# A change to a kernel

A Trainium2 kernel in raw Bass. Each change is traced through the code before it is run; then its result is given, and at the end why.

## The inputs

From the reference program:

~~~python
kernel_name = 'mk_gnn_preln_d1_gnn_r8_f48694'
_drawn_inputs = setup_inputs
def setup_inputs(seed: int=0):
    np.random.seed(seed)
    _w = jnp.asarray
    def _rec_inputs():
        import jax
        import jax.numpy as jnp
        _gk = jax.random.key(seed)
        x = -0.0003713 + 1 * jax.random.normal(jax.random.fold_in(_gk, 1), (12500, 128), jnp.float32)
        src = jax.random.randint(jax.random.fold_in(_gk, 2), (200000,), 0, 12500, jnp.int32)
        dst = jax.random.randint(jax.random.fold_in(_gk, 3), (200000,), 0, 12500, jnp.int32)
        _o = jnp.argsort(dst, stable=True)
        src = src[_o]
        dst = dst[_o]
        edge_attr_48 = -4.21973e-05 + 0.999841 * jax.random.normal(jax.random.fold_in(_gk, 11), (200000, 48), jnp.float32)
        return (x, src, dst, edge_attr_48)
    x, src, dst, edge_attr_48 = _rec_inputs()
    def _L0_gnn_setup():
        import jax, jax.numpy as jnp
        import numpy as np
        N_NODES = 12500
        N_EDGES = 200000
        NODE_DIM = 128
        EDGE_DIM = 48
        HID = 256
        OUT_DIM = 128
        IN_DIM = NODE_DIM + EDGE_DIM
        key = jax.random.key(seed)
        ks = jax.random.split(key, 10)
        def glorot(k, fan_in, fan_out):
            s = (6.0 / (fan_in + fan_out)) ** 0.5
            return jax.random.uniform(k, (fan_in, fan_out), jnp.float32, -s, s)
        return {'x': jax.random.normal(ks[0], (N_NODES, NODE_DIM), jnp.float32), 'edge_attr': jax.random.normal(ks[1], (N_EDGES, EDGE_DIM), jnp.float32), 'edge_index': jax.random.randint(ks[2], (2, N_EDGES), 0, N_NODES, jnp.int64), 'W1': glorot(ks[3], IN_DIM, HID), 'b1': jnp.zeros((HID,), jnp.float32), 'W2': glorot(ks[4], HID, HID), 'b2': jnp.zeros((HID,), jnp.float32), 'W3': glorot(ks[5], HID, OUT_DIM), 'b3': jnp.zeros((OUT_DIM,), jnp.float32)}
    _L0_gnn_all = _L0_gnn_setup()
    _L0_gnn_in = {k: v for k, v in _L0_gnn_all.items() if k in ('W1', 'b1', 'W2', 'b2', 'W3', 'b3')}
    del _L0_gnn_all
    return {'x': x, 'src': src, 'dst': dst, 'edge_attr_48': edge_attr_48, 'L0_gnn_W1': _L0_gnn_in['W1'], 'L0_gnn_b1': _L0_gnn_in['b1'], 'L0_gnn_W2': _L0_gnn_in['W2'], 'L0_gnn_b2': _L0_gnn_in['b2'], 'L0_gnn_W3': _L0_gnn_in['W3'], 'L0_gnn_b3': _L0_gnn_in['b3']}
def setup_inputs(seed=0):
    import zlib
    import numpy as np
    out = dict(_drawn_inputs(seed))
    spreads = {'L0_gnn_b1': (0.0, 0.273), 'L0_gnn_b2': (0.0, 0.1), 'L0_gnn_b3': (0.0, 0.1)}
    factors = {}
    for name, (base, spread) in spreads.items():
        noise = np.random.default_rng([zlib.crc32(name.encode()), seed]).standard_normal(out[name].shape)
        drawn = base * np.exp(spread * noise) if base else spread * noise
        out[name] = jnp.asarray(drawn.astype(out[name].dtype))
    for name, factor in factors.items():
        out[name] = (out[name] * factor).astype(out[name].dtype)
    return out
~~~

## The kernel

This version passes the check below. Parts that the changes do not touch are left out, as marked.

~~~python
from contextlib import ExitStack
import concourse.bass as bass
from concourse import mybir
ALU = mybir.AluOpType
ACT = mybir.ActivationFunctionType
AX = mybir.AxisListType
F32 = mybir.dt.float32
F32R = mybir.dt.float32r
I32 = mybir.dt.int32
def gnn_kernel(nc, x, dst, edge_attr, W1, b1, W2, b2, W3, b3, out):
    N, D = x.shape
    E, ED = edge_attr.shape
    HID = W1.shape[1]
    P = 128
    M = HID // P
    EPS = 1e-5
    PER = 4
    GROUP = P * PER
    NG = -(-E // GROUP)
    TAIL_P = (E - (NG - 1) * GROUP) // PER
    NPG = GROUP * N // E
    GPT = 14
    HALF = GPT // 2
    TILE = NPG * GPT
    TP = TILE // PER
    NT = -(-N // TILE)
    LAST_P = (N - (NT - 1) * TILE) // PER
    BANK = 512
    OVER = BANK - TILE
    WINDOW = 42
    REACH = (WINDOW - 1) / 2
    EARLY = 3
    SLACK = EARLY * NPG
    ROWS = 4
    FULL_ROWS = NG // P
    LAST_G = NG - FULL_ROWS * P
    FAR = float(1 << 20)
# ... lines 38 to 53 stand in the diff
            return g0, 0, HALF, HALF
        at = max(0, -g0)
        n = max(0, min(HALF, NG - g0))
        return g0 + at, at, n, min(n, max(at, NG - 1 - g0))
    def nodes_p(t):
        return LAST_P if isinstance(t, int) and t == NT - 1 else TP
    with ExitStack() as ctx:
        def sb(name, shape, dt=F32):
            return ctx.enter_context(nc.sbuf_tensor(name, shape, dt))
        def ps(name, shape, dt=F32):
            return ctx.enter_context(nc.psum_tensor(name, shape, dt))
        def sem(name):
            return ctx.enter_context(nc.semaphore(name))
# ... lines 67 to 78 left out
        ident = sb("ident", [P, P])
# ... lines 80 to 84 left out
        rel_rows = sb("rel_rows", [P, ROWS, GROUP])
        farthest = sb("farthest", [P, ROWS])
        centre_i = sb("centre_i", [P, ROWS], I32)
        first_i = sb("first_i", [P, ROWS], I32)
        g = {n: sb("g_" + n, [P, ROWS]) for n in (
# ... lines 90 to 108 stand in the diff
        rstd = sb("rstd", [P, 2, PER])
        nmr = sb("nmr", [P, 2, PER])
        xn = sb("xn", [P, 2, PER, D])
        resid = sb("resid", [P, 2, PER, D])
        hT_hi = sb("hT_hi", [D, TILE], F32R)
# ... lines 114 to 134 left out
        stage = ps("stage", [P, BANK])
        z = ps("z", [P, M, BANK])
        z3 = ps("z3", [P, PER, D])
# ... lines 138 to 143 stand in the diff
        s_const = sem("const_loaded")
        s_first = sem("first_dst_loaded")
# ... lines 146 to 148 left out
        s_pool_zero = sem("pool_zero")
        s_idx = sem("index_step")
        s_small0 = sem("first_offsets_placed")
        s_small0T = sem("first_offsets_transposed")
        s_off0 = sem("first_offsets_ready")
        s_small = sem("small_ready")
# ... lines 155 to 165 left out
        s_carry0 = sem("carry_zeroed")
        s_carry0_act = sem("carry_zeroed_by_act")
        s_edges = [sem(f"edges_loaded{k}") for k in range(4)]
        s_onehot = sem("onehot_ready")
# ... lines 170 to 177 stand in the diff
        s_agg_lo = sem("agg_lo_ready")
# ... lines 179 to 185 stand in the diff
        s_rstd = sem("rstd_ready")
        s_nmr = sem("minus_mean_rstd_ready")
        s_plain = sem("resid_without_b3")
# ... lines 189 to 204 left out
        def wait(eng, s, count):
            if isinstance(count, int) and count <= 0:
                return
# ... lines 208 to 219 stand in the diff
                any_invalid[0:1, 0:1], engines=[engine_type], min_val=0, max_val=NG,
                skip_runtime_bounds_check_because="it counts groups")
            with eng.If(flag):
# ... lines 223 to 230 stand in the diff
            d0 = FULL_ROWS * P * GROUP
            n = TAIL_P * PER
            last_rows = dst[d0:d0 + (LAST_G - 1) * GROUP].rearrange("(r e) -> r e", e=GROUP)
            def load_edges(i, parity, half):
                g0, at, n, full = groups_of(i, half)
                slot = 2 * parity + half
                wait(sp, s_summed, 2 * (i - 2) + half + 1)
                sp.dma_start(raw[:, slot, at:full].rearrange("p g j d -> p g (j d)"),
                             edge_attr[bass.ds(g0 * GROUP, (full - at) * GROUP), :].rearrange(
                                 "(g p j) d -> p g (j d)", p=P, j=PER)).then_inc(s_edges[slot], 16)
                if full < n:
# ... lines 242 to 253 stand in the diff
                to = out[bass.ds(t * TILE, np_ * PER), :].rearrange("(q p) d -> p q d", q=PER)
                for a, b in ([(0, TP)] if np_ == TP else [(0, 96), (96, np_)]):
                    sp.dma_start(to[a:b], out_t[a:b, parity]).then_inc(s_stored[parity], 16)
            sp.dma_start(first_i[:, 0:FULL_ROWS], rows[:, :, 0], allow_slow_non_contiguous=True).then_inc(s_first, 16)
            sp.dma_start(dst_rows[:, 0, :], rows[:, 0, :]).then_inc(s_dst0, 16)
# ... lines 259 to 263 left out
            sp.dma_start(dst_rows[:, 1:FULL_ROWS, :], rows[:, 1:FULL_ROWS, :]).then_inc(s_dst, 16)
            sp.dma_start(dst_rows[0:LAST_G - 1, FULL_ROWS, :], last_rows).then_inc(s_dst, 16)
# ... lines 266 to 272 left out
            sp.dma_start(w2_in, W2.rearrange("(m p) n -> p m n", p=P)).then_inc(s_weights, 16)
            sp.dma_start(w1x_in, W1[0:D, :]).then_inc(s_weights, 16)
            for a in (0, ROW2):
                sp.dma_start(w1e_in[a:a + ED, :], W1[D:D + ED, :]).then_inc(s_weights, 16)
            load_edges(1, 1, 1)
            sp.dma_start(b1c[:, :], b1.rearrange("(m p) -> p m", p=P), allow_slow_non_contiguous=True).then_inc(s_const, 16)
            sp.dma_start(b2c[:, :], b2.rearrange("(m p) -> p m", p=P), allow_slow_non_contiguous=True).then_inc(s_const, 16)
            sp.dma_start(b3r[:, :], b3.rearrange("(r n) -> r n", r=1).broadcast_to([P, D])).then_inc(s_const, 16)
            sp.dma_start(w3[:, :, :], W3.rearrange("(m p) n -> p m n", p=P)).then_inc(s_const, 16)
            load_x(1, 1)
# ... lines 283 to 288 stand in the diff
                                 edge_attr[bass.ds(gr * GROUP, rows * PER), :].rearrange(
                                     "(p j) d -> p (j d)", j=PER)).then_inc(s_gen_raw, 16)
                load(0, P)
                with sp.Fori(1, NG - 1) as gr:
                    sp.wait_ge(s_gen_sum, gr * NT)
                    load(gr, P)
# ... lines 295 to 308 stand in the diff
        WEIGHTS, CONSTS = 16 * 4, 16 * 4
        @block.gpsimd
        def _(pool):
            pool.iota(window_i[:, :], pattern=[[1, WINDOW]], base=0, channel_multiplier=0).then_inc(s_pool_const, 1)
            pool.iota(centre_i[:, :], pattern=[[NPG * P, ROWS]], base=0,
# ... lines 314 to 317 left out
            pool.affine_select(out=ident[:, :], in_=ones, compare_op=ALU.is_equal, fill=0.0, base=0,
                               pattern=[[-1, P]], channel_multiplier=1).then_inc(s_pool_const, 1)
            pool.memset(one[:, :], 1.0).then_inc(s_pool_const, 1)
            pool.memset(minus_half[:, :], -0.5).then_inc(s_pool_const, 1)
# ... lines 322 to 328 stand in the diff
                pool.wait_ge(s_eps, i + 1)
                wait(pool, s_xn, i - 1)
# ... lines 331 to 343 stand in the diff
            def clear_bank(k):
                act.activation(agg_ps[0:ED, k, :], zeros[0:ED, :].broadcast_to([ED, BANK]),
# ... lines 346 to 348 left out
            def clear_carry(k):
                a, b = ACT_ZEROS[k:k + 2]
                act.activation(agg_carry[:, a:b], zeros[0:ED, :].broadcast_to([ED, b - a]),
                               ACT.Copy).then_inc(s_carry0_act, 1)
            def rel_of(c):
                n = P if c < FULL_ROWS else LAST_G
                act.wait_ge(s_relT, c + 1)
                act.activation(rel[:, c * P:c * P + n, :], rows_turned(c).rearrange("p j r -> p r j"),
# ... lines 357 to 364 stand in the diff
            for k in range(2):
                clear_bank(k)
# ... lines 367 to 374 left out
                           ACT.Copy).then_inc(s_w_hi, 1)
            act.activation(w1x_hi[:, :], w1x_in, ACT.Copy).then_inc(s_w_hi, 1)
# ... lines 377 to 390 stand in the diff
                n = PER * nodes_p(t)
                act.wait_ge(s_tp, t + 1)
                wait(act, s_z1, M * t)
                act.activation(hT_hi[:, 0:n], tp[:, 0:n], ACT.Relu).then_inc(s_hT, 1)
            def split_agg(t):
                n = PER * nodes_p(t)
                act.wait_ge(s_agg, t + 1)
                wait(act, s_z1, M * t)
                act.activation(agg_hilo[0:ED, 0:n], agg[:, 0:n], ACT.Copy).then_inc(s_agg_hi, 1)
            def seed_b3(t):
                np_ = nodes_p(t)
                act.wait_ge(s_begun, 1)
                wait(act, s_out, t)
                act.activation(z3[0:np_, :, :], b3r[0:np_, :].unsqueeze(1).broadcast_to([np_, PER, D]),
                               ACT.Copy).then_inc(s_seeded, 1)
            def activate2(t):
                n = PER * nodes_p(t)
                for m in range(M):
                    act.wait_ge(s_z2, M * t + m + 1)
                    wait(act, s_z3, t)
                    act.activation(h2[:, m, 0:n], z[:, m, 0:n], ACT.Silu,
                                   bias=b2c[:, m:m + 1]).then_inc(s_h2, 1)
                    if m == 0:
                        seed_b3(t)
            def activate1(t):
                n = PER * nodes_p(t)
                for m in range(M):
                    act.wait_ge(s_z1, M * t + m + 1)
                    wait(act, s_h1_lo, M * (t - 1) + m + 1)
                    act.activation(h1[:, m, 0:n], z[:, m, 0:n], ACT.Silu,
                                   bias=b1c[:, m:m + 1]).then_inc(s_h1, 1)
# ... lines 422 to 445 stand in the diff
            pipeline(act, step)
        @block.vector
        def _(dve):
# ... lines 449 to 457 left out
                 dve.tensor_copy(g["centre"][:, :], centre_i[:, :]))
# ... lines 459 to 465 left out
            link(dve.scalar_tensor_tensor(g["parity"][:, :], g["pair"][:, :], -2.0, g["tile"][:, :],
                                          ALU.mult, ALU.add))
# ... lines 468 to 477 left out
                 dve.tensor_tensor(g["drift"][:, :], g["base"][:, :], g["centre"][:, :], ALU.subtract),
# ... lines 479 to 488 left out
                 dve.scalar_tensor_tensor(g["before"][:, :], g["place"][:, :], 0.0, g["if_before"][:, :],
                                          ALU.is_lt, ALU.mult),
# ... lines 491 to 493 left out
            link(reduce_of(P, slice(0, 1)),
                 dve.tensor_tensor(g["moved2"][:, :], g["drift"][:, :], g["before"][:, :], ALU.add),
                 dve.scalar_tensor_tensor(g["ok2"][:, :], g["drift"][:, :], float(SLACK), g["ok1"][:, :],
                                          ALU.is_le, ALU.mult))
            link(dve.tensor_tensor(g["moved3"][:, :], g["moved2"][:, :], g["behind"][:, :], ALU.add),
                 dve.scalar_tensor_tensor(g["ok3"][:, :], g["base"][:, :], 0.0, g["ok2"][:, :],
# ... lines 500 to 517 stand in the diff
                for q in range(PER):
                    mv = dve.bn_aggr(meanvar[0:np_, parity, q, :], stats[0:np_, q, :])
                mv.then_inc(s_mv, 1)
                dve.wait_ge(s_mv, i + 1)
                wait(dve, s_rstd, i)
                dve.tensor_scalar(vareps[0:np_, :], meanvar[0:np_, parity, :, 1], EPS, None,
                                  ALU.add).then_inc(s_eps, 1)
            def shift_of_norm(i, parity):
                np_ = nodes_p(i)
                dve.wait_ge(s_rstd, i + 1)
                wait(dve, s_xn, i - 1)
                dve.scalar_tensor_tensor(nmr[0:np_, parity], meanvar[0:np_, parity, :, 0], -1.0,
                                         rstd[0:np_, parity], ALU.mult, ALU.mult).then_inc(s_nmr, 1)
            def onehot_of(i, parity, half):
                g0, at, n, _ = groups_of(i, half)
                slot, cols_n = 2 * parity + half, (n - at) * PER
                cols = rel[:, :, :].rearrange("p g j -> p (g j)")[:, bass.ds(g0 * PER, cols_n)]
                return dve.tensor_tensor(onehot[:, slot, at * PER:n * PER, :],
                                         window[:, :].unsqueeze(1).broadcast_to([P, cols_n, WINDOW]),
                                         cols.unsqueeze(2).broadcast_to([P, cols_n, WINDOW]), ALU.is_equal)
            def make_onehot(i, parity, half):
                wait(dve, s_summed, 2 * (i - 2) + half + 1)
# ... lines 540 to 546 stand in the diff
                        (w1x_lo[:, :], w1x_in, w1x_hi[:, :]),
# ... lines 548 to 561 stand in the diff
            offsets_into(1, 0, GPT, FULL0 - 1)
            offsets_into(FULL0, 0, REST0).then_inc(s_off0, 1)
            dve.wait_ge(s_rel, 1)
            make_onehot(0, 0, 0)
            make_onehot(0, 0, 1)
            dve.wait_ge(s_dst, 64)
            for c in range(1, ROWS):
                rows_of(c)
            dve.wait_ge(s_relrow, ROWS)
            link(reduce_of(P, slice(1, FULL_ROWS)), reduce_of(LAST_G, slice(FULL_ROWS, ROWS)))
# ... lines 572 to 578 stand in the diff
            load_stats(0, 0)
            dve.wait_ge(s_stats, 1)
            aggregate_stats(0, 0)
            make_onehot(1, 1, 1)
            shift_of_norm(0, 0)
# ... lines 584 to 589 left out
            dve.wait_ge(s_rel, ROWS)
# ... lines 591 to 594 left out
            def general_path():
# ... lines 596 to 600 left out
                def turn(rounds, into, shift, sign):
# ... lines 602 to 605 left out
                    dve.wait_ge(s_gen_relT, ROWS * (rounds + 1))
                    for c in range(ROWS):
                        r = P if c < FULL_ROWS else LAST_G
                        ins = dve.tensor_copy(into[:, c * P:c * P + r, :],
                                              rows_turned(c, gen_row_banks).rearrange("p j r -> p r j"))
                    step_of(ins)
                dve.wait_ge(s_relT, ROWS)
# ... lines 613 to 624 stand in the diff
                def group(gr):
                    dve.tensor_copy(gen_cols[:, :], gen_rel[:, bass.ds(gr, 1), :].rearrange(
                        "p g j -> p (g j)")).then_inc(s_gen_chain, 1)
                    with dve.Fori(0, NT) as n:
# ... lines 629 to 634 left out
                        into = agg_carry[0:ED, bass.ds(n * TILE, TILE)]
                        dve.tensor_tensor(into, z3[0:ED, :, :].rearrange("p q d -> p (q d)")[:, 0:TILE], into,
                                          ALU.add).then_inc(s_gen_chain, 1)
                        dve.wait_ge(s_gen_onehot, gr * NT + n + 1)
                        dve.tensor_scalar(gen_cols[:, :], gen_cols[:, :], -float(TILE), None,
                                          ALU.add).then_inc(s_gen_chain, 1)
                    dve.wait_ge(s_gen_chain, gr * (2 * NT + 1) + 2 * NT + 1 + before)
                with dve.Fori(0, NG) as gr:
                    group(gr)
# ... lines 644 to 650 stand in the diff
                wait(dve, s_agg_lo, t)
                dve.tensor_tensor(agg[:, 0:n], agg_ps[0:ED, parity, 0:n],
                                  agg_carry[:, bass.ds(t * TILE, n)], ALU.add).then_inc(s_agg, 1)
                if has(t, 0, NT - 1):
                    over = agg_carry[:, bass.ds((t + 1) * TILE, OVER)]
                    dve.tensor_tensor(over, agg_ps[0:ED, parity, TILE:BANK], over,
                                      ALU.add).then_inc(s_carried, 1)
# ... lines 658 to 662 left out
            def relu_lo(t):
                n = PER * nodes_p(t)
                dve.wait_ge(s_hT, t + 1)
                wait(dve, s_z1, M * t)
                dve.scalar_tensor_tensor(hT_lo[:, 0:n], tp[:, 0:n], 0.0, hT_hi[:, 0:n].bitcast(F32),
                                         ALU.max, ALU.subtract).then_inc(s_hT_lo, 1)
            def h1_lo_part(t, m):
                n = PER * nodes_p(t)
                dve.wait_ge(s_h1_hi, M * t + m + 1)
# ... lines 672 to 684 stand in the diff
                dve.wait_ge(s_z3, t + 1)
                dve.wait_ge(s_plain, t + 1)
# ... lines 687 to 721 stand in the diff
            pe.wait_ge(s_pool_const, 6)
            n_groups = [P] * FULL_ROWS + [LAST_G]
            def turn_rows(c):
                r = n_groups[c]
                pe.wait_ge(s_relrow, c + 1)
                for j in range(PER):
                    tr = pe.transpose(rows_turned(c)[:, j, :],
                                      rel_rows[0:r, c, :].rearrange("r (p j) -> r j p", j=PER)[:, j, :],
                                      ident[0:r, 0:r])
# ... lines 731 to 738 stand in the diff
            def general_path():
                pe.wait_ge(s_staged, 2)
                for rounds in range(2):
                    for c, r in enumerate(n_groups):
                        pe.wait_ge(s_gen_rows, ROWS * rounds + c + 1)
# ... lines 744 to 748 left out
                def group(gr, rows):
                    with pe.Fori(0, NT) as n:
                        pe.wait_ge(s_gen_raw, (gr + 1) * 16)
                        pe.wait_ge(s_gen_onehot, gr * NT + n + 1)
                        for j in range(PER):
                            mm = pe.matmul(z3[0:ED, :, :].rearrange("p q d -> p (q d)")[:, 0:TILE],
                                           gen_raw[0:rows, j, :], gen_onehot[0:rows, j, :],
                                           start=(j == 0), stop=(j == PER - 1))
                        mm.then_inc(s_gen_sum, 1)
# ... lines 758 to 760 left out
            def batch_of(b):
                if not isinstance(b, int):
                    return 0, GPT
                return (SHIFT if b == 0 else 0), min(GPT, NG + SHIFT - b * GPT)
# ... lines 765 to 771 stand in the diff
            banks = agg_ps[:, :, :].rearrange("p k n -> p (k n)")
            pe.wait_ge(s_clear, 2)
            def sum_tile(b, parity, offsets):
                first, last = batch_of(b)
                wait(pe, s_staged, b)
                wait(pe, s_clear, min(b + 1, NT) if isinstance(b, int) else b + 1)
                for k in range(first, last, 2):
                    for half in range(2):
                        if k <= half * HALF <= k + 1 or k == first and half == 0:
                            if half * HALF < last:
                                _, _, n, full = groups_of(b, half)
                                slot = 2 * parity + half
                                pe.wait_ge(s_edges[slot], 16 * slot_turn(b, parity) + (16 if full < n else 0))
                                pe.wait_ge(s_onehot, 2 * b + half + 1)
                    for j in range(PER):
                        for side in range(min(2, last - k)):
                            half, at = divmod(k + side, HALF)
                            rows = P if at < groups_of(b, half)[3] else TAIL_P
# ... lines 790 to 796 stand in the diff
                                mm = pe.matmul(stage[ROW2:ROW2 + ED, pair * WINDOW:(pair + 1) * WINDOW], edges, into,
                                               start=(k == first and j == 0), stop=True, skip_group_check=True,
                                               tile_position=(0, ROW2))
# ... lines 800 to 816 stand in the diff
                wait(pe, s_hT_lo, t)
                for q in range(PER):
                    tr = pe.transpose(tp[:, q * np_:(q + 1) * np_], xn[0:np_, parity, q, :],
                                      ident[0:np_, 0:np_])
                tr.then_inc(s_tp, 1)
            def layer1(t):
# ... lines 823 to 829 left out
                for m in range(M):
                    cols = slice(m * P, (m + 1) * P)
                    wait(pe, s_h2, M * (t - 1) + m + 1)
# ... lines 833 to 840 left out
            def layer2(t, b):
                n = PER * nodes_p(t)
                pe.wait_ge(s_h1, M * t + M)
                offsets = None
                for m in range(M):
                    if m > 0 and b is not None:
                        offsets = offsets_of(b)
# ... lines 848 to 852 left out
                    for k in range(M):
                        pe.wait_ge(s_h1_lo, M * t + k + 1)
                        mm = pe.matmul(z[:, m, 0:n], w2_hi[:, k, cols], h1_lo[:, k, 0:n],
                                       start=False, stop=(k == M - 1))
                    mm.then_inc(s_z2, 1)
                return offsets
            def layer3(t):
                np_ = nodes_p(t)
                pe.wait_ge(s_seeded, t + 1)
                pe.wait_ge(s_h2, M * t + M)
                for q in range(PER):
                    for k in range(M):
# ... lines 865 to 871 stand in the diff
                    offsets = offsets_of(i + 1)
                if has(i, 1, NT):
                    layer1(i - 1)
                if isinstance(i, int) and i == 1:
                    pe.matmul(z3[:, :, :], ident[:, :], ident[:, :].unsqueeze(1).broadcast_to([P, PER, P]),
                              start=True, stop=True).then_inc(s_begun, 1)
                if has(i, -1, NB):
                    sum_tile(i + 1, 1 - parity, offsets)
                if has(i, 2, NT):
# ... lines 881 to 901 stand in the diff
            pe.matmul(invalid_sum[:, 1:2], g["invalid"][0:LAST_G, FULL_ROWS:ROWS], one[0:LAST_G, :],
                      start=True, stop=True, skip_group_check=True).then_inc(s_smallT, 1)
# ... lines 904 to 910 stand in the diff
    import numpy as _np
# ... lines 912 to 924 left out
~~~

## The check

Each version is built for the chip and then run in the instruction-level simulator with its race detector on. The run must end, and the outputs must be finite and agree with the reference within bounds. A version can fail by a data race, a semaphore race, a deadlock, NaN or inf, wrong values, a read of memory that it has not written, or a refusal by the build. The simulator fills memory that was never written with NaN and refuses most reads of bytes that still belong to an earlier tile.

## Change 1, to the kernel above

~~~diff
--- before.py
+++ after.py
@@ -38,16 +38,17 @@
     ROW2 = 64
     MAGIC = 1.5 * 2.0 ** 23
     assert N * GROUP == NPG * E and E % PER == 0 and N % PER == 0
-    SLOT = 16
+    SLOT = 8
     PAIRS = GPT // 2
     STAGED = PAIRS * WINDOW
     SHIFT = EARLY + 1
     NB = NT + 1
     assert SHIFT % 2 == 0 and NG + SHIFT > NT * GPT and NG + SHIFT <= NT * GPT + HALF
     assert WINDOW <= OVER and FULL_ROWS == ROWS - 1
-    LOOP_FIRST, LOOP_END = 4, 22
+    LOOP_FIRST, LOOP_END, UNROLL = 4, 20, 4
+    XSLOTS = 4
     WARM0, WARM1 = 10, 6
-    STEPS = NT + 2
+    STEPS = NT + 3
     def groups_of(b, half):
         g0 = b * GPT - SHIFT + half * HALF
         if not isinstance(b, int):
@@ -90,19 +91,20 @@
             "base", "middle", "minus_middle", "centre", "tilet", "tile", "tile_half", "pair", "parity",
             "begin", "in_tile", "at_centre", "other", "if_before", "if_behind", "from_centre",
             "drift", "place", "before", "behind", "moved1", "moved2", "moved3", "ok1", "ok2", "ok3",
-            "valid", "invalid", "far", "chosen", "placed", "shift")}
+            "valid", "invalid", "far", "chosen", "placed", "shift", "kept", "node")}
         rel = sb("rel", [P, NG, PER])
-        offset_row = sb("offset_row", [1, NB * SLOT], I32)
+        even_row = sb("even_row", [1, NB * SLOT], I32)
+        odd_row = sb("odd_row", [1, NB * SLOT], I32)
         any_invalid = sb("any_invalid", [1, 1], I32)
         raw = sb("raw", [P, 4, HALF, PER, ED])
         onehot = sb("onehot", [P, 4, HALF * PER, WINDOW])
-        staged = sb("staged", [ROW2 + ED, 2, PAIRS, WINDOW])
+        staged = sb("staged", [ED, 2, PAIRS, WINDOW])
         agg_carry = sb("agg_carry", [ED, NT * TILE + OVER])
         POOL_ZEROS = 2 * TILE
         ACT_ZEROS = (POOL_ZEROS, 14 * TILE, 25 * TILE, NT * TILE + OVER)
         gen_onehot = onehot[:, 2:4].rearrange("p s e w -> p (s e w)")[:, 0:PER * TILE].rearrange(
             "p (j n) -> p j n", j=PER)
-        x_t = sb("x_t", [P, 2, PER, D])
+        x_t = sb("x_t", [P, XSLOTS, PER, D])
         stats = sb("stats", [P, PER, 6])
         meanvar = sb("meanvar", [P, 2, PER, 2])
         vareps = sb("vareps", [P, PER])
@@ -138,6 +140,8 @@
         row_banks = (z[:, 0, :], z[:, 1, :], z3[:, :, :].rearrange("p q d -> p (q d)"), tp)
         gen_row_banks = row_banks[0:FULL_ROWS] + (stage,)
         invalid_sum = z[0:1, 1, 500:502]
+        place_row = z3[0:1, :, :].rearrange("p q d -> p (q d)")
+        node_row = stage[0:1, :]
         def rows_turned(c, banks=row_banks):
             return banks[c][:, 0:PER * (P if c < FULL_ROWS else LAST_G)].rearrange("p (j r) -> p j r", j=PER)
         s_weights = sem("weights_loaded")
@@ -170,8 +174,7 @@
         s_summed = sem("half_summed")
         s_stage_clear = sem("stage_clear")
         s_staged = sem("sums_staged")
-        s_placed = sem("batch_placed")
-        s_closed = sem("bank_closed")
+        s_odd = sem("odd_group_added")
         s_clear = sem("bank_clear")
         s_agg = sem("agg_ready")
         s_agg_hi = sem("agg_hi_ready")
@@ -179,7 +182,7 @@
         s_w_hi = sem("weights_hi_ready")
         s_w_lo = sem("weights_lo_ready")
         s_carried = sem("overhang_carried")
-        s_x = [sem(f"x_loaded{k}") for k in range(2)]
+        s_x = [sem(f"x_loaded{k}") for k in range(XSLOTS)]
         s_stats = sem("stats_ready")
         s_mv = sem("meanvar_ready")
         s_eps = sem("vareps_ready")
@@ -208,12 +211,12 @@
             eng.wait_ge(s, count)
         def pipeline(eng, step):
             for i in range(1, LOOP_FIRST):
-                step(i, i % 2)
-            with eng.Fori(LOOP_FIRST, LOOP_END, 2) as i:
-                for u in range(2):
+                step(i, i % UNROLL)
+            with eng.Fori(LOOP_FIRST, LOOP_END, UNROLL) as i:
+                for u in range(UNROLL):
                     step(i + u, u)
             for i in range(LOOP_END, STEPS):
-                step(i, i % 2)
+                step(i, i % UNROLL)
         def where_invalid(eng, engine_type, body):
             eng.wait_ge(s_off, 1)
             _, (flag,) = nc.values_load_multi_w_load_instructions(
@@ -223,8 +226,14 @@
                 body()
         def has(i, lag, count):
             return not isinstance(i, int) or 0 <= i - lag < count
-        def slot_turn(i, parity):
-            return (i - parity) // 2 + 1
+        def slot_turn(i, slot, slots=2):
+            return (i - slot) // slots + 1
+        def odds_of(b):
+            if not isinstance(b, int):
+                return range(1, GPT, 2)
+            return range(SHIFT + 1 if b == 0 else 1, min(GPT, NG + SHIFT - b * GPT), 2)
+        def odds_added(b, n):
+            return n if isinstance(b, int) and b == 0 else b * HALF - SHIFT // 2 + n
         @block.sync
         def _(sp):
             rows = dst[0:FULL_ROWS * P * GROUP].rearrange("(c r e) -> r c e", r=P, e=GROUP)
@@ -242,12 +251,12 @@
                     sp.dma_start(raw[0:TAIL_P, slot, full].rearrange("p j d -> p (j d)"),
                                  edge_attr[E - TAIL_P * PER:E, :].rearrange(
                                      "(p j) d -> p (j d)", j=PER)).then_inc(s_edges[slot], 16)
-            def load_x(t, parity):
-                wait(sp, s_plain, t - 1)
+            def load_x(t, slot):
+                wait(sp, s_plain, t - XSLOTS + 1)
                 np_ = nodes_p(t)
                 of = x[bass.ds(t * TILE, np_ * PER), :].rearrange("(q p) d -> p q d", q=PER)
                 for a, b in ([(0, TP)] if np_ == TP else [(0, 96), (96, np_)]):
-                    sp.dma_start(x_t[a:b, parity], of[a:b]).then_inc(s_x[parity], 16)
+                    sp.dma_start(x_t[a:b, slot], of[a:b]).then_inc(s_x[slot], 16)
             def store(t, parity):
                 sp.wait_ge(s_out, t + 1)
                 np_ = nodes_p(t)
@@ -283,6 +292,8 @@
             for t in (2, 3):
                 for half in range(2):
                     load_edges(t, t % 2, half)
+                if t == 2:
+                    load_x(2, 2)
             def general_loads():
                 def load(gr, rows):
                     sp.dma_start(gen_raw[0:rows].rearrange("p j d -> p (j d)"),
@@ -295,14 +306,15 @@
                 sp.wait_ge(s_gen_sum, (NG - 1) * NT)
                 load(NG - 1, TAIL_P)
             where_invalid(sp, mybir.EngineType.SP, general_loads)
-            def step(i, parity):
-                if has(i, -1, NT):
-                    load_x(i + 1, 1 - parity)
+            def step(i, turn):
+                parity = turn % 2
+                if has(i, -2, NT):
+                    load_x(i + 2, (turn + 2) % XSLOTS)
                 for half in range(2):
                     if has(i, -3, NT) or has(i, -3, NB) and half == 0:
                         load_edges(i + 3, 1 - parity, half)
-                if has(i, 2, NT):
-                    store(i - 2, parity)
+                if has(i, 3, NT):
+                    store(i - 3, 1 - parity)
             pipeline(sp, step)
             sp.wait_ge(s_stored[0], 16 * (NT // 2))
             sp.wait_ge(s_stored[1], 16 * (NT // 2 + 1))
@@ -322,7 +334,6 @@
             pool.memset(agg_hilo[:, :].bitcast(F32), 0.0).then_inc(s_pool_zero, 1)
             pool.memset(w1e_hi[:, :].bitcast(F32), 0.0).then_inc(s_pool_zero, 1)
             pool.memset(w1e_lo[:, :].bitcast(F32), 0.0).then_inc(s_pool_zero, 1)
-            pool.memset(staged[0:ROW2].rearrange("d k g w -> d (k g w)"), 0.0).then_inc(s_pool_zero, 1)
             pool.memset(agg_carry[:, 0:POOL_ZEROS], 0.0).then_inc(s_carry0, 1)
             def rstd_of(i, parity):
                 np_ = nodes_p(i)
@@ -331,13 +342,49 @@
                 wait(pool, s_nmr, i - 1)
                 pool.tensor_tensor(rstd[0:np_, parity], vareps[0:np_, :], minus_half[0:np_, :],
                                    ALU.pow).then_inc(s_rstd, 1)
-            def step(i, parity):
+            def nodes_of(b):
+                odd = odds_of(b)
+                _, nodes = nc.values_load_multi_w_load_instructions(
+                    odd_row[0:1, bass.ds(b * SLOT, len(odd))], engines=[mybir.EngineType.Pool],
+                    min_val=0, max_val=NT * TILE + OVER - WINDOW,
+                    skip_runtime_bounds_check_because="a valid group's first node is a node, else it is the centre")
+                return nodes
+            def add_odd(b, parity, nodes, early):
+                odd = odds_of(b)
+                for n, k in enumerate(odd):
+                    if (k < 2 * EARLY) != early:
+                        continue
+                    if k < 2 * EARLY:
+                        pool.wait_ge(s_staged, b + 1)
+                        wait(pool, s_carried, b - 1)
+                    else:
+                        pool.wait_ge(s_staged, b + 1)
+                        wait(pool, s_carried, b)
+                    wait(pool, s_odd, odds_added(b, n))
+                    into = agg_carry[:, bass.ds(nodes[n], WINDOW)]
+                    pool.tensor_tensor(into, staged[:, parity, k // 2, :], into, ALU.add).then_inc(s_odd, 1)
+            def step(i, turn):
+                parity = turn % 2
+                if has(i, -1, NB):
+                    nodes = nodes_of(i + 1)
                 if has(i, -1, NT):
                     rstd_of(i + 1, 1 - parity)
+                if has(i, -1, NB):
+                    add_odd(i + 1, 1 - parity, nodes, True)
+                    add_odd(i + 1, 1 - parity, nodes, False)
             pool.wait_ge(s_pool_const, 7)
+            pool.wait_ge(s_off0, 1)
+            nodes = nodes_of(0)
+            pool.wait_ge(s_carry0, 1)
+            pool.wait_ge(s_carry0_act, 1)
+            add_odd(0, 0, nodes, True)
+            add_odd(0, 0, nodes, False)
+            nodes = nodes_of(1)
             rstd_of(0, 0)
             pool.iota(tile_i[:, :], pattern=[[1, TILE]], base=0, channel_multiplier=0).then_inc(s_pool_zero, 1)
+            add_odd(1, 1, nodes, True)
             rstd_of(1, 1)
+            add_odd(1, 1, nodes, False)
             pipeline(pool, step)
         @block.scalar
         def _(act):
@@ -357,8 +404,9 @@
                                ACT.Copy).then_inc(s_rel, 1)
             def stage_sums(t, parity):
                 act.wait_ge(s_summed, 2 * t + 2)
-                wait(act, s_placed, t - 1)
-                act.activation(staged[ROW2:ROW2 + ED, parity].rearrange("d k w -> d (k w)"),
+                if not isinstance(t, int) or t > 1:
+                    act.wait_ge(s_odd, odds_added(t - 1, 0))
+                act.activation(staged[:, parity].rearrange("d k w -> d (k w)"),
                                stage[ROW2:ROW2 + ED, 0:STAGED],
                                ACT.Copy).then_inc(s_staged, 1)
             act.activation(stage[:, :], zeros[:, :].broadcast_to([P, BANK]), ACT.Copy).then_inc(s_stage_clear, 1)
@@ -377,14 +425,15 @@
             act.wait_ge(s_pool_zero, 3)
             for a in (0, ROW2):
                 act.activation(w1e_hi[a:a + ED, :], w1e_in[a:a + ED, :], ACT.Copy).then_inc(s_w_hi, 1)
-            def normalize(i, parity):
+            def normalize(i, turn):
                 np_ = nodes_p(i)
-                act.wait_ge(s_x[parity], 16 * slot_turn(i, parity) + (16 if np_ != TP else 0))
+                parity = turn % 2
+                act.wait_ge(s_x[turn], 16 * slot_turn(i, turn, XSLOTS) + (16 if np_ != TP else 0))
                 act.wait_ge(s_nmr, i + 1)
                 wait(act, s_tp, i - 1)
                 wait(act, s_plain, i - 1)
                 for q in range(PER):
-                    ln = act.activation(xn[0:np_, parity, q, :], x_t[0:np_, parity, q, :], ACT.Identity,
+                    ln = act.activation(xn[0:np_, parity, q, :], x_t[0:np_, turn, q, :], ACT.Identity,
                                         bias=nmr[0:np_, parity, q:q + 1], scale=rstd[0:np_, parity, q:q + 1])
                 ln.then_inc(s_xn, 1)
             def relu(t):
@@ -422,24 +471,24 @@
                     act.wait_ge(s_h1, M * t + m + 1)
                     wait(act, s_z2, M * t)
                     act.activation(h1_hi[:, m, 0:n], h1[:, m, 0:n], ACT.Copy).then_inc(s_h1_hi, 1)
-            def step(i, parity):
+            def step(i, turn):
+                parity = turn % 2
                 if has(i, 1, NT):
                     relu(i - 1)
-                if has(i, 1, NT):
                     split_agg(i - 1)
+                if has(i, 2, NT):
+                    activate2(i - 2)
                 if has(i, 1, NT - 2):
                     act.wait_ge(s_carried, i)
                     clear_bank(1 - parity)
-                if has(i, 2, NT):
-                    activate2(i - 2)
                 if has(i, 1, NT):
                     activate1(i - 1)
                 if has(i, 0, NT) and not (isinstance(i, int) and i == NT - 1):
-                    normalize(i, parity)
+                    normalize(i, turn)
                 if has(i, -1, NB):
                     stage_sums(i + 1, 1 - parity)
                 if isinstance(i, int) and i == NT - 2:
-                    normalize(i + 1, 1 - parity)
+                    normalize(i + 1, (turn + 1) % XSLOTS)
             clear_carry(2)
             normalize(0, 0)
             stage_sums(1, 1)
@@ -500,18 +549,20 @@
                                           ALU.is_ge, ALU.mult))
             link(dve.scalar_tensor_tensor(g["valid"][:, 0:1], farthest[:, 0:1], REACH, g["ok3"][:, 0:1],
                                           ALU.is_le, ALU.mult))
+            dve.scalar_tensor_tensor(g["node"][:, 0:1], g["drift"][:, 0:1], g["valid"][:, 0:1],
+                                     g["centre"][:, 0:1], ALU.mult, ALU.add).then_inc(s_small0, 1)
             dve.scalar_tensor_tensor(g["placed"][:, 0:1], g["moved3"][:, 0:1], g["valid"][:, 0:1],
                                      g["at_centre"][:, 0:1], ALU.mult, ALU.add).then_inc(s_small0, 1)
             link(dve.tensor_scalar(g["far"][:, 0:1], g["valid"][:, 0:1], -FAR, FAR, ALU.mult, ALU.add))
             dve.tensor_scalar(rel_rows[:, 0, :], rel_rows[:, 0, :], g["far"][:, 0:1], None,
                               ALU.add).then_inc(s_relrow, 1)
-            def load_stats(i, parity):
+            def load_stats(i, turn):
                 np_ = nodes_p(i)
-                dve.wait_ge(s_x[parity], 16 * slot_turn(i, parity) + (16 if np_ != TP else 0))
+                dve.wait_ge(s_x[turn], 16 * slot_turn(i, turn, XSLOTS) + (16 if np_ != TP else 0))
                 wait(dve, s_eps, i)
                 wait(dve, s_nmr, i - 1)
                 for q in range(PER):
-                    st = dve.bn_stats(stats[0:np_, q, :], x_t[0:np_, parity, q, :])
+                    st = dve.bn_stats(stats[0:np_, q, :], x_t[0:np_, turn, q, :])
                 st.then_inc(s_stats, 1)
             def aggregate_stats(i, parity):
                 np_ = nodes_p(i)
@@ -540,7 +591,7 @@
                 onehot_of(i, parity, half).then_inc(s_onehot, 1)
             def weights_lo():
                 dve.wait_ge(s_w_hi, 4)
-                dve.wait_ge(s_pool_zero, 5)
+                dve.wait_ge(s_pool_zero, 4)
                 for lo, whole, hi in (
                         (w2_lo[:, :, :].rearrange("p m n -> p (m n)"), w2_in.rearrange("p m n -> p (m n)"),
                          w2_hi[:, :, :].rearrange("p m n -> p (m n)")),
@@ -548,14 +599,17 @@
                         (w1e_lo[0:ED, :], w1e_in[0:ED, :], w1e_hi[0:ED, :])):
                     dve.tensor_tensor(lo, whole, hi.bitcast(F32), ALU.subtract).then_inc(s_w_lo, 1)
             dve.wait_ge(s_small0T, 1)
-            place_row = z3[0:1, :, :].rearrange("p q d -> p (q d)")
             def offsets_into(b, first, last, many=1):
                 g0 = b * GPT - SHIFT + first
+                at, to = first // 2, -(-last // 2)
                 if b == 0:
-                    first, last = first - SHIFT, last - SHIFT
-                into = offset_row[:, b * SLOT:(b + many) * SLOT].rearrange("p (b k) -> p b k", k=SLOT)[:, :, first:last]
-                return dve.tensor_copy(into, place_row[:, g0:g0 + many * (last - first)].rearrange(
-                    "p (b k) -> p b k", b=many))
+                    at, to = at - SHIFT // 2, to - SHIFT // 2
+                for side, row, of in ((0, even_row, place_row), (1, odd_row, node_row)):
+                    n = (last - first + 1 - side) // 2
+                    into = row[:, b * SLOT:(b + many) * SLOT].rearrange("p (b k) -> p b k", k=SLOT)[:, :, at:at + n]
+                    copied = dve.tensor_copy(into, of[:, g0:g0 + many * 2 * (to - at)].rearrange(
+                        "p (b k two) -> p two b k", b=many, two=2)[:, side, :, 0:n])
+                return copied
             FULL0 = (P + SHIFT) // GPT
             REST0 = (P + SHIFT) % GPT
             offsets_into(0, SHIFT, GPT)
@@ -572,7 +626,10 @@
             link(dve.scalar_tensor_tensor(g["valid"][:, 1:ROWS], farthest[:, 1:ROWS], REACH, g["ok3"][:, 1:ROWS],
                                           ALU.is_le, ALU.mult))
             link(dve.tensor_tensor(g["chosen"][:, 1:ROWS], g["moved3"][:, 1:ROWS], g["valid"][:, 1:ROWS], ALU.mult),
+                 dve.tensor_tensor(g["kept"][:, 1:ROWS], g["drift"][:, 1:ROWS], g["valid"][:, 1:ROWS], ALU.mult),
                  dve.tensor_scalar(g["invalid"][:, :], g["valid"][:, :], -1.0, 1.0, ALU.mult, ALU.add))
+            dve.tensor_tensor(g["node"][:, 1:ROWS], g["kept"][:, 1:ROWS], g["centre"][:, 1:ROWS],
+                              ALU.add).then_inc(s_small, 1)
             dve.tensor_tensor(g["placed"][:, 1:ROWS], g["chosen"][:, 1:ROWS], g["at_centre"][:, 1:ROWS],
                               ALU.add).then_inc(s_small, 1)
             make_onehot(1, 1, 0)
@@ -613,12 +670,13 @@
                 step_of(dve.tensor_scalar(g["ok1"][:, :], g["valid"][:, :], FAR, None, ALU.mult))
                 step_of(dve.scalar_tensor_tensor(g["shift"][:, :], g["invalid"][:, :], FAR, g["middle"][:, :],
                                                  ALU.mult, ALU.add))
-                dve.wait_ge(s_pool_zero, 5)
+                dve.wait_ge(s_pool_zero, 4)
                 step_of(dve.tensor_copy(tile_cols, tile_i))
                 dve.wait_ge(s_carry0, 1)
                 dve.wait_ge(s_carry0_act, len(ACT_ZEROS) - 1)
                 turn(0, gen_rel, g["ok1"], ALU.add)
                 dve.wait_ge(s_onehot, 5)
+                dve.wait_ge(s_odd, odds_added(1, EARLY))
                 turn(1, rel, g["shift"], ALU.subtract)
                 dve.wait_ge(s_summed, 4)
                 before = chain[0]
@@ -644,7 +702,7 @@
             where_invalid(dve, mybir.EngineType.DVE, general_path)
             def carry_over(t, parity):
                 n = PER * nodes_p(t)
-                dve.wait_ge(s_closed, t + 1)
+                dve.wait_ge(s_odd, odds_added(t + 1, min(EARLY, len(odds_of(t + 1)))))
                 dve.wait_ge(s_carry0, 1)
                 dve.wait_ge(s_carry0_act, len(ACT_ZEROS) - 1)
                 wait(dve, s_carried, t)
@@ -672,13 +730,14 @@
                 wait(dve, s_z2, M * t)
                 dve.tensor_tensor(h1_lo[:, m, 0:n], h1[:, m, 0:n], h1_hi[:, m, 0:n].bitcast(F32),
                                   ALU.subtract).then_inc(s_h1_lo, 1)
-            def add_x(t, parity):
+            def add_x(t, turn):
                 np_ = nodes_p(t)
+                parity = turn % 2
                 dve.wait_ge(s_xn, t + 1)
                 wait(dve, s_out, t - 1)
                 dve.scalar_tensor_tensor(resid[0:np_, parity].rearrange("p q d -> p (q d)"),
                                          xn[0:np_, parity].rearrange("p q d -> p (q d)"), 0.0,
-                                         x_t[0:np_, parity].rearrange("p q d -> p (q d)"),
+                                         x_t[0:np_, turn].rearrange("p q d -> p (q d)"),
                                          ALU.max, ALU.add).then_inc(s_plain, 1)
             def finish(t, parity):
                 np_ = nodes_p(t)
@@ -687,35 +746,37 @@
                 wait(dve, s_stored[parity], 16 * (slot_turn(t, parity) - 1))
                 dve.tensor_tensor(out_t[0:np_, parity], z3[0:np_, :, :], resid[0:np_, parity],
                                   ALU.add).then_inc(s_out, 1)
-            def step(i, parity):
+            def step(i, turn):
+                parity = turn % 2
+                first = isinstance(i, int) and i == 1
+                if has(i, -2, NB) and not first:
+                    make_onehot(i + 2, parity, 0)
                 if has(i, 1, NT):
-                    first = isinstance(i, int) and i == 1
-                    if not first:
-                        add_x(i - 1, 1 - parity)
                     carry_over(i - 1, 1 - parity)
+                if has(i, 3, NT):
+                    finish(i - 3, 1 - parity)
+                if has(i, 1, NT):
                     relu_lo(i - 1)
                     agg_lo(i - 1)
-                    if first:
-                        make_onehot(2, 0, 1)
-                        shift_of_norm(1, 1)
-                        add_x(0, 0)
-                if has(i, -2, NB):
-                    make_onehot(i + 2, parity, 0)
+                if first:
+                    make_onehot(2, 0, 1)
+                if has(i, 0, NT):
+                    shift_of_norm(i, parity)
+                if has(i, 1, NT):
+                    add_x(i - 1, (turn - 1) % XSLOTS)
+                if first:
+                    make_onehot(3, 1, 0)
                 if has(i, -1, NT):
-                    load_stats(i + 1, 1 - parity)
+                    load_stats(i + 1, (turn + 1) % XSLOTS)
                     dve.wait_ge(s_stats, i + 2)
+                if has(i, -2, NT):
+                    make_onehot(i + 2, parity, 1)
                 if has(i, 1, NT):
                     h1_lo_part(i - 1, 0)
                 if has(i, -1, NT):
                     aggregate_stats(i + 1, 1 - parity)
                 if has(i, 1, NT):
                     h1_lo_part(i - 1, 1)
-                if has(i, -2, NT):
-                    make_onehot(i + 2, parity, 1)
-                if has(i, -1, NT):
-                    shift_of_norm(i + 1, 1 - parity)
-                if has(i, 2, NT):
-                    finish(i - 2, parity)
             pipeline(dve, step)
         @block.tensor
         def _(pe):
@@ -731,8 +792,10 @@
                 tr.then_inc(s_relT, 1)
             for _ in range(WARM0):
                 pe.matmul(tp[:, 0:P], ident[:, :], ident[:, :], start=True, stop=True)
-            pe.wait_ge(s_small0, 1)
-            pe.matmul(z3[0:1, 0, :], g["placed"][:, 0:1], ident[:, :], start=True, stop=True).then_inc(s_small0T, 1)
+            pe.wait_ge(s_small0, 2)
+            pe.wait_ge(s_stage_clear, 1)
+            pe.matmul(node_row[:, 0:P], g["node"][:, 0:1], ident[:, :], start=True, stop=True)
+            pe.matmul(place_row[:, 0:P], g["placed"][:, 0:1], ident[:, :], start=True, stop=True).then_inc(s_small0T, 1)
             turn_rows(0)
             for k in range(WARM1):
                 pe.matmul(tp[:, 0:P], ident[:, :], ident[:, :], start=True, stop=True)
@@ -765,7 +828,7 @@
             def offsets_of(b):
                 first, last = batch_of(b)
                 _, offsets = nc.values_load_multi_w_load_instructions(
-                    offset_row[0:1, bass.ds(b * SLOT, last - first)], engines=[mybir.EngineType.PE],
+                    even_row[0:1, bass.ds(b * SLOT, -(-(last - first) // 2))], engines=[mybir.EngineType.PE],
                     min_val=0, max_val=2 * BANK - WINDOW,
                     skip_runtime_bounds_check_because="valid groups lie within SLACK of their tile")
                 return offsets
@@ -790,7 +853,7 @@
                             edges = raw[0:rows, 2 * parity + half, at, j, :]
                             into = onehot[0:rows, 2 * parity + half, at * PER + j, :]
                             if side == 0:
-                                mm = pe.matmul(banks[0:ED, bass.ds(offsets[k - first], WINDOW)], edges, into,
+                                mm = pe.matmul(banks[0:ED, bass.ds(offsets[(k - first) // 2], WINDOW)], edges, into,
                                                start=False, stop=True, skip_group_check=True, tile_position=(0, 0))
                             else:
                                 pair = k // 2
@@ -800,17 +863,6 @@
                             if k + side == HALF - 1 and j == PER - 1:
                                 mm.then_inc(s_summed, 1)
                 mm.then_inc(s_summed, 1 if last > HALF else 2)
-            def place_batch(b, parity, offsets):
-                first, last = batch_of(b)
-                odd = range(first + 1, last, 2)
-                pe.wait_ge(s_staged, b + 1)
-                for k in odd:
-                    mm = pe.matmul(banks[0:ED, bass.ds(offsets[k - first], WINDOW)], ident[0:ROW2 + ED, ROW2:ROW2 + ED],
-                                   staged[:, parity, k // 2, :], start=False, stop=True, skip_group_check=True)
-                    if k == min(odd[-1], 2 * EARLY - 1) and has(b, 1, NB):
-                        mm.then_inc(s_closed, 1)
-                if has(b, 0, NT):
-                    mm.then_inc(s_placed, 1)
             def transposes(t, parity):
                 np_ = nodes_p(t)
                 pe.wait_ge(s_xn, t + 1)
@@ -865,7 +917,8 @@
                         mm = pe.matmul(z3[0:np_, q, :], h2[:, k, q * np_:(q + 1) * np_],
                                        w3[:, k, :], start=False, stop=(k == M - 1), skip_group_check=True)
                 mm.then_inc(s_z3, 1)
-            def step(i, parity):
+            def step(i, turn):
+                parity = turn % 2
                 if has(i, 2, NT):
                     offsets = layer2(i - 2, i + 1 if has(i, -1, NB) else None)
                 elif has(i, -1, NB):
@@ -881,21 +934,18 @@
                     layer3(i - 2)
                 if has(i, 0, NT):
                     transposes(i, parity)
-                if has(i, -1, NB):
-                    place_batch(i + 1, 1 - parity, offsets)
             pe.wait_ge(s_stage_clear, 1)
             pe.wait_ge(s_off0, 1)
             offsets = offsets_of(0)
             sum_tile(0, 0, offsets)
             for c in range(1, ROWS):
                 turn_rows(c)
-            pe.wait_ge(s_pool_zero, 4)
-            place_batch(0, 0, offsets)
             offsets = offsets_of(1)
-            pe.wait_ge(s_small, 1)
+            pe.wait_ge(s_small, 2)
             pe.wait_ge(s_rel, ROWS)
             for c in range(1, ROWS):
-                pe.matmul(z3[0:1, c, :], g["placed"][:, c:c + 1], ident[:, :], start=True, stop=True)
+                pe.matmul(node_row[:, c * P:(c + 1) * P], g["node"][:, c:c + 1], ident[:, :], start=True, stop=True)
+                pe.matmul(place_row[:, c * P:(c + 1) * P], g["placed"][:, c:c + 1], ident[:, :], start=True, stop=True)
             for c in range(FULL_ROWS):
                 pe.matmul(invalid_sum[:, 0:1], g["invalid"][:, c:c + 1], one[:, :],
                           start=(c == 0), stop=(c == FULL_ROWS - 1))
@@ -904,7 +954,6 @@
             sum_tile(1, 1, offsets)
             where_invalid(pe, mybir.EngineType.PE, general_path)
             transposes(0, 0)
-            place_batch(1, 1, offsets)
             pipeline(pe, step)
 _INS = ["x", "dst", "edge_attr_48", "L0_gnn_W1", "L0_gnn_b1", "L0_gnn_W2", "L0_gnn_b2", "L0_gnn_W3", "L0_gnn_b3"]
 def kernel(**inputs):
~~~

### Trace

1. The hunks in order.
 - Constants: `SLOT` 16→8, `UNROLL` 4, `LOOP_END` 22→20, `XSLOTS = 4`, `STEPS = NT + 3`.
 - Buffers: `even_row` and `odd_row` replace `offset_row`; `staged` moves to partitions 0..47; `x_t` gets 4 slots; `g` gains `kept` and `node`; `place_row` (z3) and `node_row` (stage) become shared names.
 - Semaphores: `s_placed` and `s_closed` go, `s_odd` comes, `s_x` becomes four.
 - SP: `load_x` runs two tiles ahead, `store` one step later.
 - Pool: loads odd nodes and adds `staged` into `agg_carry`; the `staged` memset goes.
 - ACT: `stage_sums` waits on `s_odd`; `normalize` takes an x slot; `activate2` comes before `clear_bank`.
 - DVE: computes `node`, fills both offset rows, waits on `s_odd` in `carry_over`; its step is reordered, with `shift_of_norm(i)` in place of `shift_of_norm(i + 1)` and `finish(i - 3)`.
 - PE: transposes `node` as well as `placed`; `place_batch` goes.

2. Numbers. N=12500, E=200000, NG=391, NPG=32, TILE=448, TP=112, NT=28, LAST_P=101, NB=29, SHIFT=4, STEPS=31. Steps 1..3 are Python integers, 4..19 are the loop (four trips of four), and 20..30 are integers.

3. Space. `x_t` grows by 2*4*128*4 = 4096 bytes per partition. The two rows take 2*29*8*4 = 1856 bytes, equal to the old row's 29*16*4. `staged` keeps its per-partition length, and `g` gains two tensors of 16 bytes each. Lines 114 to 134 are left out, so no total can be formed.

4. Does the `s_odd` count agree? Batch 0 has odd k = 5,7,9,11,13, five adds. `odds_added(1, 0)` = 7-2+0 = 5. Batch 28 has `min(14, 395-392)` = 3 groups, so k=1 only; `carry_over(27)` waits for 28*7-2+1 = 195, and batches 0..27 give 194 with one more from batch 28. The counts agree.

5. Do Pool's adds and DVE's carry collide in `agg_carry`? Early adds of batch b (k=1,3,5) wait for `s_carried` b-1, and `carry_over(b-1)` waits for those adds. Late adds (k≥7) wait for `s_carried` b, that is, for `carry_over(b-1)` to finish. Each add waits for the count of the previous one by `wait(pool, s_odd, odds_added(b, n))`. Batch 28 has no late add, and its early wait of 27 is reached, since `carry_over(26)` increments. Ordered.

6. Are the zeros in place before Pool's adds? Pool's preamble waits for `s_carry0` and only one `s_carry0_act`. Batches 2 and up wait on `s_carried`, and `carry_over` itself waits for all of `s_carry0_act` (3). The same chain carries DVE's later writes of `odd_row` (batch 9 onward) to Pool, as they precede `carry_over` on DVE and its `where_invalid` waits on `s_off`.

7. `place_batch` took `s_closed` with it, which also told DVE that the even matmuls were over. Now `s_odd` follows `pool.wait_ge(s_staged, b + 1)`, `staged` follows `act.wait_ge(s_summed, 2 * t + 2)`, and PE increments that at the end of `sum_tile`. The bank read in `carry_over(t)` therefore follows all of batch t+1. Reuse of `staged` parity is covered: `stage_sums(2)` waits for 5, all of batch 0.

8. `node_row` lies in `stage`, quadrant 0, while the odd sums use partitions 64..111. The Trainium skill's PSUM page keeps the written bits and bank conflicts per bank and 32-partition quadrant, so `start=True` there leaves the sums alone. PE waits for `s_stage_clear` first and for `s_small0` at 2, so both columns exist. New Pool operands are all SBUF, which suits an engine without PSUM access.

9. x slots. `load_x(t)` waits for `s_plain` t-3, so `add_x(t-4)` is over. Tile 27 uses slot 3: loads 3,7,..,23 give 96, two halves give 32, total 128; the wait is 16*7+16 = 128. Exact.

10. Resid and store: `add_x(t)` waits for `s_out` t-1, so `finish(t-2)` is over. In DVE step i, `finish(i-3)` comes before `add_x(i-1)`, so that wait is met.

11. First trip, for progress. DVE step 1 begins with `carry_over(0)`, needing `s_odd` 8: Pool's early adds of batch 1, which precede `rstd_of(1, 1)`. `staged` for batch 1 comes from ACT after `normalize(0, 0)`. Then `relu_lo(0)` needs ACT's `relu(0)`, the first act of ACT step 1. Only after that does DVE run `shift_of_norm(1)`, and ACT needs it at `normalize(1)`, late in its step 1. Progress is possible.

12. Middle trip, i=10. ACT step 10 starts with `relu(9)`, which releases DVE's `relu_lo(9)`; DVE reaches `shift_of_norm(10)`; ACT then passes `act.wait_ge(s_nmr, i + 1)` = 11 in `normalize(10)`. Pool's late adds of batch 10 wait for `carry_over(9)` in DVE step 10, which needs only the early adds. No cycle.

13. End trip: does the special case for the last tile fit the moved shift? ACT step 26 holds `if isinstance(i, int) and i == NT - 2:` then `normalize(i + 1, (turn + 1) % XSLOTS)`. So tile 27 is normalized at the end of ACT step 26, waiting for `s_nmr` ≥ 28.

14. Who makes `s_nmr` 28? `shift_of_norm(0, 0)` gives 1 and step i gives i+1 by `if has(i, 0, NT): shift_of_norm(i, parity)`. The 28th comes from DVE step 27. In the earlier order step 26 called `shift_of_norm(i + 1)`, so it came in time.

15. What stands before it in DVE step 27? `carry_over(26)`: needs the early adds of batch 27, from `stage_sums(27)`, which ACT issues before `normalize(27)`; met. `finish(24)`: needs `layer3(24)` of PE step 26; met. Then `relu_lo(26)`: `dve.wait_ge(s_hT, t + 1)` = 27.

16. `s_hT` is incremented once per `relu`, and `relu(26)` is the first act of ACT step 27. ACT is a strict FIFO queue by the Trainium skill's TensorE page, and its sequence stands at `normalize(27)` in step 26. So ACT waits for DVE's `shift_of_norm(27)`, and DVE waits in `relu_lo(26)` for ACT's `relu(26)`. Neither count can come from another engine. Step 26 is an integer step, so the special case is really emitted.

17. Weighing. The cycle of steps 13 to 16 is fixed by two programs in order and occurs on every schedule. The other new accesses (`agg_carry`, `node_row`, `staged`, x slots) are closed by printed waits, though space and the hidden preambles are not fully visible. The forecast is a hang near the end of the pipeline, ACT at `s_nmr` ≥ 28 against DVE at `s_hT` ≥ 27.

Verdict before the run: it deadlocks (chance of passing: 3 in 100).

### Result

The version deadlocked.

~~~text
DeadlockException: Deadlock detected!
simulate(): machine quiescent with 5 timeline(s) still parked — deadlock:
  Core 0: DVE waits for ACT, ACT waits for DVE.
  The program has branches, so an instruction said to be still to come may never run.
  Core 0: DVE is stuck at I-3482 (EventSemaphore, just before kernel.py:725): hT_hi_ready (Sem155) is 26 and must be >= 27. ACT I-2349 (Activation, kernel.py:443) would add 1, but comes 6 instructions after I-2342, where ACT is stuck; 1 more instruction would add to it.
  Core 0: ACT is stuck at I-2342 (EventSemaphore, just before kernel.py:436): minus_mean_rstd_ready (Sem149) is 27 and must be >= 28. DVE I-3488 (TensorScalarPtr, kernel.py:580) would add 1, but comes 4 instructions after I-3482, where DVE is stuck.
  Core 0: PL is stuck at I-1680 (EventSemaphore, just before kernel.py:365): sums_staged (Sem132) is 28 and must be >= 29. ACT I-2376 (Activation, kernel.py:409) would add 1, but comes 24 instructions after I-2342, where ACT is stuck.
  Core 0: PE is stuck at I-6156 (EventSemaphore, just before kernel.py:885): hT_lo_ready (Sem156) is 26 and must be >= 27. DVE I-3483 (TensorScalarPtr, kernel.py:725) would add 1, but comes 1 instruction after I-3482, where DVE is stuck; 1 more instruction would add to it.
  Core 0: SP is stuck at I-384 (DMACopy, kernel.py:265): out_ready (Sem164) is 25 and must be >= 26. DVE I-3507 (TensorTensor, kernel.py:747) would add 1, but comes 15 instructions after I-3482, where DVE is stuck; 2 more instructions would add to it.
~~~

## Trying a fix

Steps 13 to 16 found this cycle: ACT stands at `s_nmr` 27 of 28 in `normalize(27)`, DVE at `s_hT` 26 of 27 in `relu_lo(26)`. A repair must put ACT's `relu(26)` before `normalize(27)`, so tile 27 belongs in step 27.

~~~diff
--- before.py
+++ after.py
@@ -484,10 +484,8 @@
                 if has(i, 1, NT):
                     activate1(i - 1)
-                if has(i, 0, NT) and not (isinstance(i, int) and i == NT - 1):
+                if has(i, 0, NT):
                     normalize(i, turn)
                 if has(i, -1, NB):
                     stage_sums(i + 1, 1 - parity)
-                if isinstance(i, int) and i == NT - 2:
-                    normalize(i + 1, (turn + 1) % XSLOTS)
             clear_carry(2)
             normalize(0, 0)
~~~

Tile 27 now follows the order of every middle tile: `relu(26)` releases `relu_lo(26)`, `shift_of_norm(27)` brings `s_nmr` to 28, and `normalize(27)` feeds PE's `transposes(27)`. Its slot stays 3 and its load count 128. `stage_sums(28)` then allows the 195th odd add before `carry_over(27)`. Steps 28 to 30 and the output comparison were hidden by the hang; their printed counts agree, so the remaining risk lies in values or unprinted lines. Chance of passing: 88 in 100.

The patched version passed the check.

The run confirms that the cycle is gone and that steps 28 to 30 end with values within bounds; the patched version was not run on a chip. The patch cures the fault by removing the early special case. It gives up the issue of `normalize(27)` ahead of ACT step 27. The statement before the run that a repair must put `relu(26)` before `normalize(27)` is too strong. Moving `shift_of_norm(i, parity)` before `relu_lo(i - 1)` in DVE's step would also break the cycle, since the 28th `s_nmr` would no longer stand behind the wait for `relu(26)`; no run tested it.

## Why change 1 failed

Two queues in program order block each other when each wait's only producer stands behind the other wait. The rule comes from the code. Before the change the same special case was safe, because DVE step 26 ran `shift_of_norm(i + 1, 1 - parity)`, ahead of any wait on ACT step 27. The Trainium skill's hang page lists unsatisfiable waits as a cause of hangs, so a chip would hang too (not run).

The trace in hindsight. Steps 13 to 16 decided the case and hold. Step 15's claim that `finish(24)` is met agrees with the message, since `out_ready` is 25. Step 4 recounts: 5 + 27*7 = 194, and one add of batch 28 gives 195.

Step 3 left the space total open, and step 6 rests partly on left-out lines for the carry clearing. The failing version built and ran up to DVE step 27, so space is settled for the build. The patched version keeps the `s_odd`, `node_row` and `x_t` code and met no fault in the simulator, which settles nothing about the chip. No second fault showed behind the first.

To carry over. When a producer is moved to a later pipeline step, check every wait on its count, special cases at the first and last trips included: one that runs early may now wait on an increment that stands behind that consumer engine's own later work.
